# A change to a kernel

A Trainium2 kernel in raw Bass. Each change is traced through the code before it is run; then its result is given, and at the end why.

## The inputs

From the reference program:

~~~python
kernel_name = 'mk_audio_tower_d1_tok_audfeat512_r4_913191'
~~~

The reference program's inputs, by name, type and shape:

~~~text
x: float32 [16, 32, 750]
L0_tok_W_ve: float32 [128, 32]
L0_tok_b_ve: float32 [128]
L0_tok_W_lin: float32 [128, 128]
L0_tok_b_lin: float32 [128]
L0_attn_wq: float32 [128, 128]
L0_attn_bq: float32 [128]
L0_attn_wk: float32 [128, 128]
L0_attn_bk: float32 [128]
L0_attn_wv: float32 [128, 128]
L0_attn_bv: float32 [128]
L0_attn_wg: float32 [128, 128]
L0_attn_bg: float32 [128]
L0_ffn_Wr: float32 [128, 8]
L0_ffn_W1: float32 [8, 128, 512]
L0_ffn_b1: float32 [8, 512]
L0_ffn_W2: float32 [8, 512, 128]
L0_ffn_b2: float32 [8, 128]
~~~

## The kernel

This version passes the check below. Parts that the changes do not touch are left out, as marked.

~~~python
from contextlib import ExitStack
import numpy as np
import concourse.bass as bass
from concourse import mybir
F32 = mybir.dt.float32
BF16 = mybir.dt.bfloat16
I32 = mybir.dt.int32
U32 = mybir.dt.uint32
ALU = mybir.AluOpType
ACT = mybir.ActivationFunctionType
AX_X = mybir.AxisListType.X
B, CH, T, D = 16, 32, 750, 128
H, DH = 8, 16
C = 125
NC = T // C
HALF = NC // 2
N = B * T
E, F, CAP = 8, 512, 1024
FT = F // 128
G = CAP // 128
TILES = N // C
RUN = 4
# ... lines 23 to 25 left out
RSTD_AT = D + E + 1
# ... lines 27 to 35 left out
        self.no, self.pair, self.slot = no, pair, slot
def item(no):
    return Item(no, no // 2, no % 2)
def early(it, n):
    return it is not None and isinstance(it.no, int) and it.no < n
# ... lines 41 to 50 stand in the diff
POWER_AT = {PER_BLOCK * j - 3: j for j in range(1, BLOCKS)}
SPREAD_AT = {PER_BLOCK * j - 2: j for j in range(1, BLOCKS)}
def unit_order():
    order = [("n0", 0), ("n1", 0), ("w", 0), ("r0", 0), ("r1", 0)]
    for n in range(-1, B + 1):
        own, after, before = 0 <= n < B, n + 1 < B, n >= 1
        if after:
# ... lines 58 to 85 stand in the diff
    def laid(a, n):
        return np.zeros((128, n)) if a is None else a
    p = np.arange(128)
# ... lines 89 to 97 stand in the diff
        "lin_bias": laid(lin_bias, 1),
        "router": laid(router, E),
        "centre": np.eye(128) - 1.0 / 128,
        "same_item": (p[:, None] // CH == p[None, :] // CH),
        "eps": np.full((128, 1), EPS),
        "block_mean": (p[:, None] // CH == np.arange(BLOCKS)[None, :]) / 128.0,
# ... lines 104 to 118 stand in the diff
        "k_of": np.broadcast_to(np.arange(1, 4)[None, :], (128, 3)),
# ... lines 120 to 125 stand in the diff
            (np.arange(B)[None, :] * NC + np.arange(NC)[:, None]).reshape(-1)])[None, :],
            (128, (128 + G) * RUN + TILES)),
    }
    at = 0
# ... lines 130 to 134 left out
    return np.ascontiguousarray(np.concatenate(cols, axis=1))
def program(nc, x, w1, b1, w2, b2, consts, bias_row, out):
# ... lines 137 to 142 left out
    with ExitStack() as ctx:
# ... lines 144 to 147 left out
        def sem(name):
            return ctx.enter_context(nc.semaphore(name))
        cst = sb("cst", [128, consts.shape[1]])
        numbers16 = sb("numbers16", [128, (128 + G) * RUN + TILES], BF16)
        def const(name, rows=128):
            at, n = CONSTS[name]
            return cst[0:rows, at:at + n]
# ... lines 155 to 158 left out
        def s1(name, shape, dt=F32):
            return stage1.enter_context(nc.sbuf_tensor(name, shape, dt))
# ... lines 161 to 175 left out
        prod = s1("prod", [128, T])
        var_tok = s1("var_tok", [C, NC, PER_BLOCK])
        rstd_tok = s1("rstd_tok", [C, NC, PER_BLOCK])
        rstd_wide = s1("rstd_wide", [C, NC, PER_BLOCK, CH])
        s_norm = [s1(f"s_norm{k}", [128, T]) for k in range(2)]
# ... lines 181 to 196 stand in the diff
            return stage1.enter_context(nc.psum_tensor(name, shape, F32))
        bank = p1("bank", [128, BANKS, 512])
        ps_score = p1("ps_score", [128, 4, 512])
        embedding_in = sem("embedding_in")
        consts_in = sem("consts_in")
# ... lines 202 to 206 left out
        zeros_set = sem("zeros_set")
# ... lines 208 to 211 left out
        rstd1_done = sem("rstd1_done")
        rstd_spread = sem("rstd_spread")
        normed = sem("normed")
        e_loaded = [sem(f"e_loaded{k}") for k in range(PER_BLOCK)]
        r_loaded = [sem(f"r_loaded{k}") for k in range(PER_BLOCK)]
# ... lines 217 to 228 stand in the diff
        moments2_step = sem("moments2_step")
        rstd2_done = sem("rstd2_done")
        row_done = sem("row_done")
# ... lines 232 to 236 left out
        def chunk(c):
            return slice(c * C, (c + 1) * C)
        def half_of(k):
            return slice(k * HALF * C, (k + 1) * HALF * C)
        def bank_of(unit, no):
            return bank[:, AT[(unit, no)] % BANKS, :]
        def all_steps(step):
            for n in range(-1, B + 2):
                own = n if 0 <= n < B else None
                after = n + 1 if n + 1 < B else None
                before = n - 1 if 1 <= n <= B else None
                last = n - 2 if n >= 2 else None
                step(n, own, after, before, last)
        @block.sync
        def _(sp):
# ... lines 252 to 254 left out
            sp.dma_start(cst[:, FIRST:], consts[:, FIRST:]).then_inc(consts_in, 16)
            for at in (0, 64):
                sp.dma_start(w_raw[at + CH + 1:at + CH + 2, :, :].rearrange("p k d -> p (k d)"),
                             bias_row[:, :]).then_inc(consts_in, 16)
            def load(it):
                j, lo, slot = it // PER_BLOCK, it % PER_BLOCK * CH, it % PER_BLOCK
                mine = slice(lo, lo + CH)
                if it < PER_BLOCK:
                    sp.wait_ge(ones_set, 4 * PER_BLOCK)
                sp.wait_ge(smooth_done, j + 1)
                if j:
                    sp.wait_ge(filled["o1"], it - PER_BLOCK + 1)
                for at in (0, 64):
                    sp.dma_start(r_in[slot][at:at + CH, :], smooth[mine, j, :]).then_inc(r_loaded[slot], 16)
                sp.wait_ge(normed, 2 * j + 2)
                sp.wait_ge(read["r1"], j + 1)
                if j:
                    sp.wait_ge(filled["u2"], it - PER_BLOCK + 1)
# ... lines 273 to 278 left out
            def step(n, own, after, before, last):
# ... lines 280 to 286 left out
                if before is not None:
                    slot = before % 2
                    sp.wait_ge(read["o1"], before + 1)
# ... lines 290 to 293 left out
        def _(pe):
            pe.wait_ge(embedding_in, 16 * 2)
            pe.matmul(bank[:, 1, 0:CH + 1], const("lin_T"), const("ve"), start=True, stop=True)
            pe.matmul(bank[:, 2, 0:E], const("centre"), const("router"), start=True, stop=True).then_inc(setup_pe, 1)
            pe.wait_ge(setup_act, 1)
            pe.matmul(bank[:, 3, 0:CH + 1], const("centre"), we_d[:, :], start=True, stop=True).then_inc(setup_pe, 1)
            pe.wait_ge(setup_act, 2)
            centred = wec_d[:, 0:CH].unsqueeze(1).broadcast_to([D, PER_BLOCK, CH])
            for g in range(PER_BLOCK):
                rows = slice(g * CH, (g + 1) * CH)
                pe.matmul(bank[rows, 0, 0:128], wec_d[:, 0:CH], centred, start=True, stop=True, skip_group_check=True)
                pe.matmul(bank[rows, 0, 128:129], wec_d[:, 0:CH], wec_d[:, CH:CH + 1], start=True, stop=True,
                          skip_group_check=True)
# ... lines 307 to 311 left out
            def projection_weights():
                pe.wait_ge(consts_in, 16 * 3)
# ... lines 314 to 316 left out
            def keep_warm(n):
                for k in range(n):
                    pe.matmul(ps_score[:, 3, :], const("centre"), const("projections"), start=True, stop=True)
            def claim(unit, no):
                at = AT[(unit, no)]
                if at >= BANKS:
                    former, of = ORDER[at - BANKS]
                    if former[0] == "a":
                        pe.wait_ge(gated, batch_no(of, int(former[1])) + 1)
                    else:
                        pe.wait_ge(read[former], of + 1)
                return bank[:, at % BANKS, :]
# ... lines 329 to 376 stand in the diff
                    pe.wait_ge(setup_act, 3)
                    pe.wait_ge(squares_set, 1)
                pe.wait_ge(smooth_done, j + 1)
                for k in range(2):
                    ps = claim(f"n{k}", j)
                    pe.matmul(ps[:, 0:HALF * C], a_blk[:, :], smooth[:, j, half_of(k)], start=True,
                              stop=True).then_inc(filled[f"n{k}"], 1)
            def variance_unit(j):
                pe.wait_ge(read["n1"], j + 1)
                ps = claim("w", j)
# ... lines 387 to 389 left out
                m.then_inc(filled["w"], 1)
            def spread_units(j):
                pe.wait_ge(rstd_spread, j + 1)
                for k in range(2):
                    ps = claim(f"r{k}", j)
# ... lines 395 to 397 left out
                    m.then_inc(filled[f"r{k}"], 1)
            def feature_units(it, k):
                slot = it % PER_BLOCK
                if k == 0:
                    pe.wait_ge(e_loaded[slot], (it // PER_BLOCK + 1) * 64)
                for name, w, at in (("q", 0, 0), ("k", 1, 64)):
                    ps = claim(f"{name}{k}", it)
                    pe.matmul(ps[:, 0:HALF * C], w_raw[at:at + CH + 2, w, :], e_in[slot][at:at + CH + 2, half_of(k)],
                              start=True, stop=True).then_inc(filled[f"{name}{k}"], 1)
# ... lines 407 to 410 left out
            def token_units(it):
                ps = [claim(f"u{k}", it) for k in range(2)]
                for t in range(2):
                    for k, at in enumerate((0, 64)):
                        m = token_unit(it, ps[k], k, t, at)
                        if t:
                            m.then_inc(filled[f"u{k}"], 1)
            def last_tokens_and_gate(it):
                ps = claim("u2", it)
                for k in range(2):
                    m = token_unit(it, ps, 2, k, 0)
                    if k:
                        m.then_inc(filled["u2"], 1)
# ... lines 424 to 443 stand in the diff
                ps = [claim(f"o{k}", it) for k in range(2)]
                for c in range(HALF):
                    for k, at in enumerate((0, 64)):
# ... lines 447 to 456 stand in the diff
            projection_weights()
            variance_unit(0)
            keep_warm(8)
            spread_units(0)
            keep_warm(11)
            pe.wait_ge(setup_act, 4)
            def step(n, own, after, before, last):
                if own is not None:
                    scores(own, 1)
                if after is not None:
                    feature_units(after, 0)
# ... lines 468 to 491 stand in the diff
            act.dma_start(xin[:, 0, :], x_rows[0:128, :]).then_inc(x_in[0], 16)
            for j in range(1, BLOCKS):
                act.dma_start(xin[:, j, :], x_rows[j * 128:(j + 1) * 128, :]).then_inc(x_in[j], 16)
            act.wait_ge(setup_pe, 1)
            act.activation(we_d[:, 0:CH], bank[:, 1, 0:CH], ACT.Copy, scale=0.5 * ALPHA)
            act.activation(we_d[:, CH:CH + 1], bank[:, 1, CH:CH + 1], ACT.Identity, bias=const("lin_bias"))
            act.copy(o_rhs[:, D:D + E], bank[:, 2, 0:E]).then_inc(setup_act, 1)
            act.wait_ge(setup_pe, 2)
            act.copy(wec_d[:, :], bank[:, 3, 0:CH + 1]).then_inc(setup_act, 1)
# ... lines 501 to 503 left out
            act.activation(b_eps[:, :], bank[0:C, 2, 0:1], ACT.Identity, bias=const("eps", C),
                           scale=1.0 / D).then_inc(setup_act, 1)
            act.wait_ge(setup_pe, 4)
            act.copy(h_w[0:CH + 1, :], ps_score[0:CH + 1, 0, 0:D + E])
            act.copy(h_w[64:64 + CH + 1, :], ps_score[64:64 + CH + 1, 0, 0:D + E])
            act.wait_ge(setup_pe, 5)
            for at in (0, 64):
                i = act.copy(w_raw[at:at + CH + 1, :, :].rearrange("p k d -> p (k d)"), ps_score[at:at + CH + 1, 1, :])
# ... lines 512 to 527 stand in the diff
                    act.wait_ge(rows_out[it % 2], it // 2 * 16)
                act.wait_ge(filled[f"o{k}"], it + 1)
                act.copy(row_sb[it % 2][:, k * HALF:(k + 1) * HALF, 0:D + E],
                         bank_of(f"o{k}", it)[0:C, 0:HALF * (D + E)].rearrange("p (c d) -> p c d", d=D + E)
                         ).then_inc(read[f"o{k}"], 1)
            def gates(it):
                if it >= 2:
# ... lines 535 to 550 stand in the diff
            def keep_rstd(j):
                if j >= 2:
                    for k in range(PER_BLOCK):
                        act.wait_ge(e_loaded[k], (j - 1) * 64)
                for k in range(2):
                    act.wait_ge(normed, 2 * j + k + 1)
                    act.copy(rstd_rows[j % 2][:, half_of(k)], bank_of(f"r{k}", j)[:, 0:HALF * C]
                             ).then_inc(read[f"r{k}"], 1)
            def keep_logits(it):
                act.wait_ge(row_done, it + 1)
# ... lines 561 to 581 stand in the diff
            fills = 0
            for k in range(PER_BLOCK):
                for part in (e_in[k][CH:CH + 2, :], e_in[k][64 + CH:64 + CH + 2, :], r_in[k][CH:CH + 1, :],
                             r_in[k][64 + CH:64 + CH + 1, :]):
                    if fills:
                        pool.wait_ge(ones_set, fills)
# ... lines 588 to 616 stand in the diff
                    pool.wait_ge(rows_out[it % 2], it // 2 * 16)
                pool.tensor_tensor(row_sb[it % 2][:, :, RSTD_AT], moments2[:, :, 1], const("half", C)[:, 0:NC],
# ... lines 619 to 639 stand in the diff
            dve.memset(keep9[:, :], 1.0 - ALPHA)
            dve.memset(diff[:, 0:1], 0.0).then_inc(diff_done, 1)
            def smooth_diff(j):
# ... lines 643 to 645 left out
                dve.tensor_tensor(diff[:, 1:T], xin[:, j, 1:T], xin[:, j, 0:T - 1], ALU.subtract).then_inc(diff_done, 1)
            def smooth_forward(j):
                dve.wait_ge(diff_done, 2 * j + 2)
                dve.tensor_scalar(last_diff[:, :], diff[:, T - 1:T], 1.0 / ALPHA, None, ALU.mult).then_inc(diff_done, 1)
                if j:
                    dve.wait_ge(smooth_done, j)
                dve.tensor_tensor_scan(fwd[:, :], keep9[:, :], diff[:, :], 0.0, ALU.mult, ALU.add).then_inc(fwd_done, 1)
# ... lines 653 to 660 left out
            def norm_products(j):
                dve.wait_ge(setup_act, 3)
                if j:
                    dve.wait_ge(filled["w"], j)
                dve.wait_ge(smooth_done, j + 1)
                for k in range(2):
                    dve.wait_ge(filled[f"n{k}"], j + 1)
                    dve.scalar_tensor_tensor(prod[:, half_of(k)], bank_of(f"n{k}", j)[:, 0:HALF * C], a_twice[:, 0:1],
                                             smooth[:, j, half_of(k)], ALU.add, ALU.mult).then_inc(read[f"n{k}"], 1)
# ... lines 670 to 681 stand in the diff
                                rstd_tok[:, :, :].rearrange("p c b -> p (c b)").unsqueeze(2)
                                .broadcast_to([C, NC * PER_BLOCK, CH])).then_inc(rstd_spread, 1)
            def norm_rows(j):
                if j >= 2:
                    for k in range(PER_BLOCK):
                        dve.wait_ge(e_loaded[k], (j - 1) * 64)
                for k in range(2):
# ... lines 689 to 705 stand in the diff
                    dve.wait_ge(gate_done, it + 1)
# ... lines 707 to 735 stand in the diff
                                       products[:, :, :].rearrange("p v m -> p (v m)"), 0.0, ALU.mult,
# ... lines 737 to 744 stand in the diff
                                  bank_of(f"u{k}", it)[0:C, :].rearrange("p (t d) -> p t d", t=2)[:, :, 0:D],
                                  const("k_decay", C).unsqueeze(1).broadcast_to([C, 2, D]),
                                  ALU.mult).then_inc(keys_read, 1)
            def norm_stats(it, k):
                src = row_sb[it % 2]
                dve.wait_ge(read[f"o{k}"], it + 1)
                for c in range(k * HALF, (k + 1) * HALF):
                    i = dve.bn_stats(stats2[:, c, :], src[:, c, 0:D])
                i.then_inc(stats2_done, 1)
            def norm_moments(it):
                dve.wait_ge(stats2_done, 2 * it + 2)
                if it:
                    dve.wait_ge(row_done, it)
                for c in range(NC):
                    i = dve.bn_aggr(moments2[:, c, :], stats2[:, c, :])
                i.then_inc(moments2_step, 1)
                dve.wait_ge(moments2_step, 2 * it + 1)
                dve.tensor_scalar(moments2[:, :, 1], moments2[:, :, 1], EPS, None, ALU.add).then_inc(moments2_step, 1)
            def finish_rows(it):
                row = row_sb[it % 2]
                dve.wait_ge(rstd2_done, it + 1)
                dve.scalar_tensor_tensor(row[:, :, MEAN_AT], moments2[:, :, 0], -1.0, row[:, :, RSTD_AT],
                                         ALU.mult, ALU.mult)
                dve.tensor_tensor(row[:, :, D:D + E], row[:, :, D:D + E],
                                  row[:, :, RSTD_AT].unsqueeze(2).broadcast_to([C, NC, E]), ALU.mult
                                  ).then_inc(row_done, 1)
# ... lines 771 to 775 left out
            dve.tensor_tensor(a_blk[:, :], bank[:, 0, 0:128], const("same_item"), ALU.mult).then_inc(squares_set, 1)
# ... lines 777 to 779 left out
            variances(0)
            smooth_backward(1)
            smooth_sum(1)
            spread_rstd(0)
            norm_rows(0)
            def step(n, own, after, before, last):
# ... lines 786 to 818 stand in the diff
                    spread_rstd(POWER_AT[n])
            all_steps(step)
# ... lines 821 to 955 left out
        def _(pe):
# ... lines 957 to 967 left out
            with pe.Fori(0, ROUNDS // UNROLL) as i:
                for j in range(UNROLL):
                    r = i * UNROLL + j
                    pe.wait_ge(thresholds_set, r + 1)
                    pe.matmul(banks[5][:, 0:3], const("same_expert"), const("sign_base"), start=True, stop=False,
                              skip_group_check=True)
                    pe.wait_ge(counted_act, r + 1)
                    pe.matmul(banks[5][:, 1:3], const("same_expert"), sign_sums[:, :], start=False, stop=False,
                              skip_group_check=True)
                    pe.wait_ge(counted_dve, r + 1)
                    pe.matmul(banks[5][:, 0:2], const("same_twice"), counts[:, :], start=False, stop=True,
                              skip_group_check=True).then_inc(totals_done, 1)
            pe.wait_ge(rows_ranked, 1)
            pe.matmul(banks[4][:, 0:1], const("earlier_row"), sure_rank[:, T - 1:T], start=True, stop=True)
            pe.matmul(banks[4][:, 1:2], const("earlier_row"), band_rank[:, T - 1:T], start=True, stop=False,
                      skip_group_check=True)
            pe.matmul(banks[4][:, 1:2], const("same_expert"), sure_rank[:, T - 1:T], start=False, stop=True,
                      skip_group_check=True).then_inc(offsets_done, 1)
# ... lines 986 to 1317 left out
~~~

## The check

Each version is built for the chip and then run in the instruction-level simulator with its race detector on. The run must end, and the outputs must be finite and agree with the reference within bounds. A version can fail by a data race, a semaphore race, a deadlock, NaN or inf, wrong values, a read of memory that it has not written, or a refusal by the build. The simulator fills memory that was never written with NaN and refuses most reads of bytes that still belong to an earlier tile. The race detector takes semaphore waits and drains, with what follows from them, as order. Queue order serves between TensorE's matmuls and transposes, except in the row-tile case below; on another engine it does not order a compute instruction's write after an earlier compute instruction's read, whatever the distance. It also counts as data races, when nothing orders them, two engines on one PSUM bank and 32-partition quadrant, reads included; two matmuls from different row tiles of one tiling mode into one bank and quadrant; and two Pool instructions in which different Q7 cores both read or both write the same 16 partitions, the cores being counted from each operand's start partition. A wait on an engine's compute instruction covers its earlier compute instructions. Most reads of SBUF or PSUM bytes last written under another tensor's name are refused, padding included.

## Change 1, to the kernel above

~~~diff
--- before.py
+++ after.py
@@ -41,10 +41,8 @@
 BANKS = 4
 BLOCKS = 4
 PER_BLOCK = B // BLOCKS
-SUB = 64
-SUBS = (slice(0, SUB), slice(SUB, C))
-BATCH = NC // 2
-STATES = 2 * NC - 1
+BATCH = 2
+BATCHES = NC // BATCH
 SMOOTH_AT = {PER_BLOCK * j - 6: j for j in range(2, BLOCKS)}
 NORM_AT = {PER_BLOCK * j - 5: j for j in range(1, BLOCKS)}
 VARIANCE_AT = {PER_BLOCK * j - 4: j for j in range(1, BLOCKS)}
@@ -58,28 +56,30 @@
             order += [("q0", n + 1), ("k0", n + 1), ("q1", n + 1), ("k1", n + 1)]
         if n in SPREAD_AT:
             order += [("r0", SPREAD_AT[n]), ("r1", SPREAD_AT[n])]
-        if before:
-            order += [("o0", n - 1), ("o1", n - 1)]
+        if own:
+            order += [("a0", n)]
+        if after:
+            order += [("u0", n + 1), ("u1", n + 1), ("u2", n + 1), ("g0", n + 1), ("g1", n + 1)]
         if n in VARIANCE_AT:
             order += [("w", VARIANCE_AT[n])]
         if own:
-            order += [("a00", n), ("a01", n)]
+            order += [("a1", n)]
         if after:
-            order += [("u0", n + 1), ("u1", n + 1), ("u2", n + 1), ("g0", n + 1), ("g1", n + 1)]
+            order += [("s", n + 1)]
+        if before:
+            order += [("o0", n - 1), ("o1", n - 1)]
         if n in NORM_AT:
             order += [("n0", NORM_AT[n]), ("n1", NORM_AT[n])]
         if own:
-            order += [("a10", n), ("a11", n)]
-        if after:
-            order += [("s0", n + 1), ("s1", n + 1)]
+            order += [("a2", n)]
     return order
 ORDER = unit_order()
 AT = {u: k for k, u in enumerate(ORDER)}
 UNITS = sorted({u for u, _ in ORDER if u[0] != "a"})
 def batch_no(it_no, b):
-    return it_no * 2 + b
-def tiles_of(b):
-    return range((1 - b) * BATCH, (2 - b) * BATCH)
+    return it_no * BATCHES + b
+def first_of(b):
+    return NC - BATCH * (b + 1)
 CONSTS = {}
 FIRST = D + CH + 1 + 1 + E + 128 + 128 + 1 + 4 + 128
 def constants(lin_T=None, ve=None, lin_bias=None, router=None, projections=None):
@@ -89,9 +89,6 @@
     head = p // DH
     gamma = 1.0 - 2.0 ** (-5.0 - head.astype(np.float64))
     i = np.arange(C)
-    local = np.where(p < SUB, p, p - SUB)
-    sizes = np.array([s.stop - s.start for s in SUBS])
-    hop = gamma[:, None] ** sizes[(STATES - 1 - np.arange(STATES)) % 2][None, :]
     parts = {
         "lin_T": laid(lin_T, D),
         "ve": laid(ve, CH + 1),
@@ -104,15 +101,12 @@
         "ident": np.eye(128),
         "projections": laid(projections, 4 * D),
         "ones": np.ones((128, 128)),
-        "mask": ((local[:, None, None] >= np.arange(SUB)[None, None, :]) * gamma[None, ::DH, None] ** local[:, None, None]
-                 ).reshape(128, H * SUB),
-        "gate_decay": gamma[:, None] ** (-local[None, :C]) / np.sqrt(DH),
-        "k_decay": gamma[None, :] ** local[:, None],
-        "state_decay": np.broadcast_to((hop * (np.arange(STATES) > 0))[:, None, :], (128, 32, STATES)
-                                       ).reshape(128, 32 * STATES),
-        "pair_decay": ((head[:, None, None] % 2 == np.arange(32)[None, :, None] // DH) * hop[:, None, :]
-                       ).reshape(128, 32 * STATES),
-        "parity": head[:, None] % 2 == np.arange(2)[None, :],
+        "mask": ((p[:, None, None] >= i[None, None, :]) * gamma[None, ::DH, None] ** p[:, None, None]).reshape(128, H * C),
+        "gate_decay": gamma[:, None] ** (-i[None, :]) / np.sqrt(DH),
+        "k_decay": gamma[None, :] ** p[:, None],
+        "state_decay": np.where(np.arange(NC - 1)[None, None, :] > 0, gamma[:, None, None] ** C,
+                                np.zeros((128, 32, NC - 1))).reshape(128, 32 * (NC - 1)),
+        "pair_decay": (head[:, None] % 2 == np.arange(32)[None, :] // DH) * gamma[:, None] ** C,
         "same_expert": (p[:, None] % E == p[None, :] % E),
         "earlier_row": (p[:, None] % E == p[None, :] % E) & (p[:, None] // E < p[None, :] // E),
         "expert_of": (p[:, None] % E == np.arange(E)[None, :]),
@@ -120,6 +114,7 @@
         "same_twice": 2.0 * (p[:, None] % E == p[None, :] % E),
         "sign_base": np.broadcast_to(np.array([0, T - DVE_PART, T])[None, :], (128, 3)),
         "partition": p[:, None],
+        "parity": head[:, None] % 2 == np.arange(2)[None, :],
         "half": np.full((128, NC * PER_BLOCK), -0.5),
         "numbers": np.broadcast_to(np.concatenate([
             np.repeat(np.arange(128), RUN), np.repeat(np.arange(G), RUN),
@@ -181,16 +176,16 @@
         rstd_rows = [s1(f"rstd_rows{k}", [128, T]) for k in range(2)]
         e_in = [s1(f"e_in{k}", [98, T]) for k in range(PER_BLOCK)]
         r_in = [s1(f"r_in{k}", [97, T]) for k in range(PER_BLOCK)]
-        q = s1("q", [D, 2, NC, 2 * SUB])
-        q_pair = s1("q_pair", [D, 2, 2, NC, 2 * SUB])
+        q = [s1(f"q{k}", [D, T]) for k in range(2)]
+        q_pair = [s1(f"q_pair{k}", [D, 2, T]) for k in range(2)]
         k_feat = [s1(f"k_feat{k}", [D, T]) for k in range(2)]
         k_tok = s1("k_tok", [C, NC, D])
-        v_split = s1("v_split", [C, 2, NC, 2 * D])
-        gate = s1("gate", [D, 2, NC, 2 * SUB])
-        prob = [s1(f"prob{k}", [C, H // 2, BATCH, 2, SUB]) for k in range(2)]
-        attn = [s1(f"attn{k}", [D, NC, 2 * SUB]) for k in range(2)]
-        products = s1("products", [D, 32, STATES])
-        state = [s1(f"state{k}", [D, 32, STATES]) for k in range(2)]
+        v_split = [s1(f"v_split{k}", [C, NC, 2 * D]) for k in range(2)]
+        gate = [s1(f"gate{k}", [D, T]) for k in range(2)]
+        prob = [s1(f"prob{k}", [C, H // 2, BATCH, 2, C]) for k in range(2)]
+        attn = [s1(f"attn{k}", [D, T]) for k in range(2)]
+        products = s1("products", [D, 32, NC - 1])
+        state = [s1(f"state{k}", [D, 32, NC - 1]) for k in range(2)]
         stats2 = s1("stats2", [C, NC, 6])
         moments2 = s1("moments2", [C, NC, 2])
         def p1(name, shape):
@@ -217,12 +212,12 @@
         filled = {u: sem(f"filled_{u}") for u in UNITS}
         read = {u: sem(f"read_{u}") for u in UNITS}
         keys_read = sem("keys_read")
-        paired = sem("paired")
         valued = sem("valued")
         gated = sem("gated")
         scored = sem("scored")
-        masked = sem("masked")
-        state_step = sem("state_step")
+        low_masked = sem("low_masked")
+        high_copied = sem("high_copied")
+        high_masked = sem("high_masked")
         state_done = sem("state_done")
         gate_done = sem("gate_done")
         stats2_done = sem("stats2_done")
@@ -329,48 +324,43 @@
             def scores(it, b):
                 no = batch_no(it, b)
                 if b == 0:
-                    pe.wait_ge(paired, 2 * it + 2)
                     pe.wait_ge(read["k1"], it + 1)
                 if no:
-                    pe.wait_ge(masked, no)
-                for t, c in enumerate(tiles_of(b)):
-                    for half, sub in enumerate(SUBS):
-                        for g in range(4):
-                            rows = slice(32 * g, 32 * g + 32)
-                            m = pe.matmul(ps_score[sub, g, t * 128:(t + 1) * 128],
-                                          k_feat[it % 2][rows, c * C + sub.start:c * C + sub.stop],
-                                          q_pair[rows, it % 2, :, c, half * SUB:(half + 1) * SUB],
-                                          start=True, stop=True, skip_group_check=True)
+                    pe.wait_ge(low_masked, no)
+                    pe.wait_ge(high_copied, no)
+                for t in range(BATCH):
+                    mine = chunk(first_of(b) + t)
+                    for g in range(4):
+                        rows = slice(32 * g, 32 * g + 32)
+                        m = pe.matmul(ps_score[0:C, g, t * 2 * C:(t + 1) * 2 * C], k_feat[it % 2][rows, mine],
+                                      q_pair[it % 2][rows, :, mine], start=True, stop=True, skip_group_check=True)
                 m.then_inc(scored, 1)
             def values(it, b):
                 no = batch_no(it, b)
-                out = [claim(f"a{b}{half}", it) for half in range(2)]
+                out = claim(f"a{b}", it)
                 if b == 0:
                     pe.wait_ge(state_done, it + 1)
                     for k in range(3):
                         pe.wait_ge(read[f"u{k}"], it + 1)
-                begun = [False, False]
-                for t, c in enumerate(tiles_of(b)):
-                    for half in range(2):
-                        m = STATES - 1 - 2 * c - half
-                        if m < 0:
-                            continue
+                begun = False
+                for t in range(BATCH):
+                    c = first_of(b) + t
+                    if c == NC - 1:
+                        continue
+                    for g in range(4):
+                        rows = slice(32 * g, 32 * g + 32)
+                        pe.matmul(out[rows, t * C:(t + 1) * C], state[it % 2][rows, :, NC - 2 - c],
+                                  q[it % 2][rows, chunk(c)], start=not begun, stop=False, skip_group_check=True)
+                    begun = True
+                pe.wait_ge(low_masked, no + 1)
+                pe.wait_ge(high_masked, no + 1)
+                for t in range(BATCH):
+                    for e in range(2):
                         for g in range(4):
                             rows = slice(32 * g, 32 * g + 32)
-                            pe.matmul(out[half][rows, t * SUB:(t + 1) * SUB], state[it % 2][rows, :, m],
-                                      q[rows, it % 2, c, half * SUB:(half + 1) * SUB],
-                                      start=not begun[half], stop=False, skip_group_check=True)
-                        begun[half] = True
-                pe.wait_ge(masked, no + 1)
-                for t, c in enumerate(tiles_of(b)):
-                    for e in range(2):
-                        for half, sub in enumerate(SUBS):
-                            for g in range(4):
-                                rows = slice(32 * g, 32 * g + 32)
-                                m = pe.matmul(out[half][rows, t * SUB:(t + 1) * SUB],
-                                              v_split[sub, it % 2, c, e * D + 32 * g:e * D + 32 * g + 32],
-                                              prob[no % 2][sub, g, t, e, :],
-                                              start=False, stop=(e == 1), skip_group_check=True)
+                            m = pe.matmul(out[rows, t * C:(t + 1) * C],
+                                          v_split[it % 2][:, first_of(b) + t, e * D + 32 * g:e * D + 32 * g + 32],
+                                          prob[no % 2][:, g, t, e, :], start=False, stop=(e == 1), skip_group_check=True)
                 m.then_inc(valued, 1)
             def norm_units(j):
                 if j == 0:
@@ -424,20 +414,17 @@
                     pe.matmul(claim(f"g{k}", it)[:, 0:HALF * C], w_raw[64:64 + CH + 2, 3, :],
                               e_in[it % PER_BLOCK][64:64 + CH + 2, half_of(k)],
                               start=True, stop=True).then_inc(filled[f"g{k}"], 1)
-            def state_units(it):
-                ps = [claim(f"s{half}", it) for half in range(2)]
+            def state_unit(it):
                 pe.wait_ge(keys_read, it * 3 + 3)
                 pe.wait_ge(read["u2"], it + 1)
-                for m in range(STATES):
-                    c, half = divmod(STATES - m, 2)
-                    sub = SUBS[half]
-                    v = v_split[sub, it % 2, c, :].rearrange("p (a d) -> p a d", d=DH)
+                ps = claim("s", it)
+                for c in range(NC - 1, 0, -1):
+                    at = (NC - 1 - c) * 32
+                    v = v_split[it % 2][:, c, :].rearrange("p (a d) -> p a d", d=DH)
                     for g in range(4):
-                        i = pe.matmul(ps[half][g * 32:(g + 1) * 32, m // 2 * 32:m // 2 * 32 + 32],
-                                      k_tok[sub, c, g * 32:(g + 1) * 32], v[:, 2 * g:2 * g + 10:9, :],
-                                      start=True, stop=True, skip_group_check=True)
-                    if m >= STATES - 2:
-                        i.then_inc(filled[f"s{half}"], 1)
+                        m = pe.matmul(ps[g * 32:(g + 1) * 32, at:at + 32], k_tok[:, c, g * 32:(g + 1) * 32],
+                                      v[:, 2 * g:2 * g + 10:9, :], start=True, stop=True, skip_group_check=True)
+                m.then_inc(filled["s"], 1)
             def output_units(it):
                 slot = it % PER_BLOCK
                 pe.wait_ge(r_loaded[slot], (it // PER_BLOCK + 1) * 32)
@@ -447,10 +434,10 @@
                         pe.matmul(ps[k][0:C, c * (D + E):(c + 1) * (D + E)],
                                   r_in[slot][at:at + CH + 1, chunk(k * HALF + c)], h_w[at:at + CH + 1, :],
                                   start=(c == 0), stop=False, skip_group_check=True)
-                pe.wait_ge(gated, batch_no(it, 1) + 1)
+                pe.wait_ge(gated, batch_no(it, BATCHES - 1) + 1)
                 for k in range(2):
                     for c in range(HALF):
-                        m = pe.matmul(ps[k][0:C, c * (D + E):(c + 1) * (D + E)], attn[it % 2][:, k * HALF + c, 0:C],
+                        m = pe.matmul(ps[k][0:C, c * (D + E):(c + 1) * (D + E)], attn[it % 2][:, chunk(k * HALF + c)],
                                       o_rhs[:, :], start=False, stop=True, skip_group_check=True)
                     m.then_inc(filled[f"o{k}"], 1)
             norm_units(0)
@@ -468,24 +455,30 @@
                     feature_units(after, 1)
                 if n in SPREAD_AT:
                     spread_units(SPREAD_AT[n])
-                if before is not None:
-                    output_units(before)
+                if own is not None:
+                    values(own, 0)
+                if n < 0:
+                    keep_warm(4)
+                if own is not None:
+                    scores(own, 2)
+                if after is not None:
+                    token_units(after)
+                    last_tokens_and_gate(after)
                 if n in VARIANCE_AT:
                     variance_unit(VARIANCE_AT[n])
                 if own is not None:
-                    values(own, 0)
+                    values(own, 1)
                 if n < 0:
-                    keep_warm(8)
+                    keep_warm(4)
                 if after is not None:
                     scores(after, 0)
-                    token_units(after)
-                    last_tokens_and_gate(after)
+                    state_unit(after)
+                if before is not None:
+                    output_units(before)
                 if n in NORM_AT:
                     norm_units(NORM_AT[n])
                 if own is not None:
-                    values(own, 1)
-                if after is not None:
-                    state_units(after)
+                    values(own, 2)
             all_steps(step)
         @block.scalar
         def _(act):
@@ -512,16 +505,21 @@
             i.then_inc(setup_act, 1)
             def features(it, k):
                 act.wait_ge(filled[f"q{k}"], it + 1)
-                if k == 0:
-                    if it >= 2:
-                        act.wait_ge(valued, batch_no(it - 1, 0))
-                    else:
-                        act.wait_ge(zeros_set, 4)
-                act.copy(q[:, it % 2, k * HALF:(k + 1) * HALF, 0:C],
-                         bank_of(f"q{k}", it)[:, 0:HALF * C].rearrange("p (c i) -> p c i", i=C)
-                         ).then_inc(read[f"q{k}"], 1)
+                if k == 0 and it >= 2:
+                    act.wait_ge(valued, batch_no(it - 1, 0))
+                src = bank_of(f"q{k}", it)[:, 0:HALF * C]
+                for e in range(2):
+                    act.activation(q_pair[it % 2][:, e, half_of(k)], src, ACT.Copy, scale=const("parity")[:, e:e + 1])
+                act.copy(q[it % 2][:, half_of(k)], src).then_inc(read[f"q{k}"], 1)
                 act.wait_ge(filled[f"k{k}"], it + 1)
                 act.copy(k_feat[it % 2][:, half_of(k)], bank_of(f"k{k}", it)[:, 0:HALF * C]).then_inc(read[f"k{k}"], 1)
+            def copy_scores(it, b):
+                no = batch_no(it, b)
+                act.wait_ge(scored, no + 1)
+                if no >= 2:
+                    act.wait_ge(valued, no - 1)
+                act.copy(prob[no % 2][:, 2:4, :, :, :].rearrange("p g t e i -> p g (t e i)"),
+                         ps_score[0:C, 2:4, 0:BATCH * 2 * C]).then_inc(high_copied, 1)
             def rows(it, k):
                 if k == 0 and it >= 2:
                     act.wait_ge(h2_out[it % 2], it // 2 * 16)
@@ -535,16 +533,18 @@
                     act.wait_ge(gated, batch_no(it - 1, 0))
                 for k in range(2):
                     act.wait_ge(filled[f"g{k}"], it + 1)
-                    act.activation(gate[:, it % 2, k * HALF:(k + 1) * HALF, 0:C],
-                                   bank_of(f"g{k}", it)[:, 0:HALF * C].rearrange("p (c i) -> p c i", i=C),
+                    act.activation(gate[it % 2][:, half_of(k)], bank_of(f"g{k}", it)[:, 0:HALF * C],
                                    ACT.Silu).then_inc(read[f"g{k}"], 1)
             def values_out(it, k):
-                if k == 0 and it >= 2:
-                    act.wait_ge(valued, batch_no(it - 1, 0))
+                if k == 0:
+                    if it >= 2:
+                        act.wait_ge(valued, batch_no(it - 1, 0))
+                    else:
+                        act.wait_ge(zeros_set, it + 1)
                 act.wait_ge(keys_read, it * 3 + k + 1)
                 first = NC - 2 - 2 * k
                 src = bank_of(f"u{k}", it)[0:C, :].rearrange("p (t g e d) -> p t g e d", t=2, e=2, d=DH)
-                dst = v_split[:, it % 2, first:first + 2, :].rearrange("p t (w g e d) -> p t w g e d", w=2, e=2, d=DH)
+                dst = v_split[it % 2][:, first:first + 2, :].rearrange("p t (w g e d) -> p t w g e d", w=2, e=2, d=DH)
                 for e in range(2):
                     i = act.copy(dst[:, :, e, :, e, :], src[:, :, 4:8, e, :])
                 i.then_inc(read[f"u{k}"], 1)
@@ -561,21 +561,27 @@
                 act.copy(logits[:, :, it * E:(it + 1) * E], row_sb[it % 2][:, :, D:D + E]).then_inc(logits_kept, 1)
             keep_rstd(0)
             def step(n, own, after, before, last):
+                if own is not None:
+                    copy_scores(own, 1)
                 if after is not None:
                     features(after, 0)
                     features(after, 1)
                 if n in SPREAD_AT:
                     keep_rstd(SPREAD_AT[n])
+                if own is not None:
+                    copy_scores(own, 2)
+                if after is not None:
+                    values_out(after, 0)
+                    values_out(after, 1)
+                    values_out(after, 2)
+                    gates(after)
+                if after is not None:
+                    copy_scores(after, 0)
                 if last is not None:
                     keep_logits(last)
                 if before is not None:
                     rows(before, 0)
                     rows(before, 1)
-                if after is not None:
-                    values_out(after, 0)
-                    values_out(after, 1)
-                    values_out(after, 2)
-                    gates(after)
             all_steps(step)
         @block.gpsimd
         def _(pool):
@@ -588,29 +594,26 @@
                     pool.memset(part, 1.0).then_inc(ones_set, 1)
                     fills += 1
             pool.wait_ge(ones_set, fills)
-            pool.memset(q[:, :, :, C:], 0.0).then_inc(zeros_set, 1)
-            pool.memset(q_pair[:, :, :, :, C:].rearrange("p a e c i -> p (a e c) i"), 0.0).then_inc(zeros_set, 1)
-            pool.memset(gate[:, :, :, C:], 0.0).then_inc(zeros_set, 1)
-            pool.memset(v_split[:, :, :, :], 0.0).then_inc(zeros_set, 1)
-            def pair_queries(it, k):
-                pool.wait_ge(read[f"q{k}"], it + 1)
-                if k == 0:
-                    if it >= 2:
-                        pool.wait_ge(scored, batch_no(it - 1, 0))
-                    else:
-                        pool.wait_ge(consts_in, 16 * 3)
-                for e in range(2):
-                    i = pool.tensor_scalar(q_pair[:, it % 2, e, k * HALF:(k + 1) * HALF, 0:C],
-                                           q[:, it % 2, k * HALF:(k + 1) * HALF, 0:C], const("parity")[:, e:e + 1], None,
-                                           ALU.mult)
-                i.then_inc(paired, 1)
-            def first_rstd(j):
-                pool.wait_ge(read["w"], j + 1)
-                if j:
-                    pool.wait_ge(rstd_spread, j)
-                pool.tensor_tensor(rstd_tok[:, :, :].rearrange("p c b -> p (c b)"),
-                                   var_tok[:, :, :].rearrange("p c b -> p (c b)"), const("half", C), ALU.pow
-                                   ).then_inc(rstd1_done, 1)
+            for k in range(2):
+                pool.memset(v_split[k][:, :, :], 0.0).then_inc(zeros_set, 1)
+            def mask_high(it, b):
+                no = batch_no(it, b)
+                if no == 0:
+                    pool.wait_ge(consts_in, 16 * 3)
+                pool.wait_ge(high_copied, no + 1)
+                high = prob[no % 2][:, 2:4, :, :, :].rearrange("p g t e i -> p g t (e i)")
+                pool.tensor_tensor(high, high, const("mask", C).rearrange("p (g i) -> p g i", g=4)[:, 2:4, :].unsqueeze(2)
+                                   .broadcast_to([C, 2, BATCH, 2 * C]), ALU.mult).then_inc(high_masked, 1)
+            def first_rstd(j, pieces=range(3)):
+                if 0 in pieces:
+                    pool.wait_ge(read["w"], j + 1)
+                    if j:
+                        pool.wait_ge(rstd_spread, j)
+                n = NC // 3
+                for k in pieces:
+                    pool.tensor_tensor(rstd_tok[:, k * n:(k + 1) * n, :].rearrange("p c b -> p (c b)"),
+                                       var_tok[:, k * n:(k + 1) * n, :].rearrange("p c b -> p (c b)"),
+                                       const("half", C)[:, 0:n * PER_BLOCK], ALU.pow).then_inc(rstd1_done, 1)
             def second_rstd(it):
                 pool.wait_ge(moments2_step, 2 * it + 2)
                 if it >= 2:
@@ -619,21 +622,29 @@
                                    ALU.pow).then_inc(rstd2_done, 1)
             def decay_gate(it):
                 pool.wait_ge(read["g1"], it + 1)
-                g = gate[:, it % 2, :, 0:C]
+                g = gate[it % 2][:, :].rearrange("p (c i) -> p c i", i=C)
                 pool.tensor_tensor(g, g, const("gate_decay").unsqueeze(1).broadcast_to([D, NC, C]),
                                    ALU.mult).then_inc(gate_done, 1)
             pool.wait_ge(consts_in, 16 * 3)
             first_rstd(0)
             def step(n, own, after, before, last):
-                if after is not None:
-                    pair_queries(after, 0)
-                    pair_queries(after, 1)
-                if n in POWER_AT:
-                    first_rstd(POWER_AT[n])
+                j = POWER_AT.get(n)
+                if own is not None:
+                    mask_high(own, 1)
+                if j:
+                    first_rstd(j, (0,))
+                if last is not None:
+                    second_rstd(last)
+                if own is not None:
+                    mask_high(own, 2)
+                if j:
+                    first_rstd(j, (1,))
                 if after is not None:
                     decay_gate(after)
-                if before is not None:
-                    second_rstd(before)
+                if after is not None:
+                    mask_high(after, 0)
+                if j:
+                    first_rstd(j, (2,))
             all_steps(step)
         @block.vector
         def _(dve):
@@ -670,12 +681,12 @@
             def variances(j):
                 dve.wait_ge(filled["w"], j + 1)
                 if j:
-                    dve.wait_ge(rstd1_done, j)
+                    dve.wait_ge(rstd1_done, 3 * j)
                 dve.tensor_scalar(var_tok[:, :, :].rearrange("p c b -> p (c b)"),
                                   bank_of("w", j)[0:C, 0:NC * PER_BLOCK], b_eps[:, 0:1], None, ALU.add
                                   ).then_inc(read["w"], 1)
             def spread_rstd(j):
-                dve.wait_ge(rstd1_done, 1 + j)
+                dve.wait_ge(rstd1_done, 3 * (1 + j))
                 if j:
                     dve.wait_ge(filled["r1"], j)
                 dve.tensor_copy(rstd_wide[:, :, :, :].rearrange("p c b s -> p (c b) s"),
@@ -689,17 +700,15 @@
                     dve.wait_ge(filled[f"r{k}"], j + 1)
                     dve.tensor_tensor(s_norm[j % 2][:, half_of(k)], bank_of(f"r{k}", j)[:, 0:HALF * C],
                                       smooth[:, j, half_of(k)], ALU.mult).then_inc(normed, 1)
-            def mask_scores(it, b):
+            def mask_low(it, b):
                 no = batch_no(it, b)
                 dve.wait_ge(scored, no + 1)
                 if no >= 2:
                     dve.wait_ge(valued, no - 1)
-                for lo in (0, 2):
-                    i = dve.tensor_tensor(prob[no % 2][:, lo:lo + 2, :, :, :].rearrange("p g t e i -> p g t (e i)"),
-                                          ps_score[0:C, lo:lo + 2, 0:BATCH * 128].rearrange("p g (t i) -> p g t i", t=BATCH),
-                                          const("mask", C).rearrange("p (g i) -> p g i", g=4)[:, lo:lo + 2, :].unsqueeze(2)
-                                          .broadcast_to([C, 2, BATCH, 128]), ALU.mult)
-                i.then_inc(masked, 1)
+                dve.tensor_tensor(prob[no % 2][:, 0:2, :, :, :].rearrange("p g t e i -> p g t (e i)"),
+                                  ps_score[0:C, 0:2, 0:BATCH * 2 * C].rearrange("p g (t i) -> p g t i", t=BATCH),
+                                  const("mask", C).rearrange("p (g i) -> p g i", g=4)[:, 0:2, :].unsqueeze(2)
+                                  .broadcast_to([C, 2, BATCH, 2 * C]), ALU.mult).then_inc(low_masked, 1)
             def gated_out(it, b):
                 no = batch_no(it, b)
                 if b == 0:
@@ -707,29 +716,18 @@
                     if it >= 2:
                         dve.wait_ge(filled["o1"], it - 1)
                 dve.wait_ge(valued, no + 1)
-                first = AT[(f"a{b}0", it)] % BANKS
-                lo, hi = tiles_of(b).start, tiles_of(b).stop
-                to = attn[it % 2][:, lo:hi, :].rearrange("p t (h i) -> p t h i", h=2)
-                by = gate[:, it % 2, lo:hi, :].rearrange("p t (h i) -> p t h i", h=2)
-                if first + 1 < BANKS:
-                    i = dve.tensor_tensor(to, bank[:, first:first + 2, 0:BATCH * SUB].rearrange("p h (t i) -> p t h i", i=SUB),
-                                          by, ALU.mult)
-                else:
-                    for half in range(2):
-                        ps = bank_of(f"a{b}{half}", it)[:, 0:BATCH * SUB].rearrange("p (t i) -> p t i", i=SUB)
-                        i = dve.tensor_tensor(to[:, :, half, :], ps, by[:, :, half, :], ALU.mult)
-                i.then_inc(gated, 1)
+                mine = slice(first_of(b) * C, (first_of(b) + BATCH) * C)
+                dve.tensor_tensor(attn[it % 2][:, mine], bank_of(f"a{b}", it)[:, 0:BATCH * C], gate[it % 2][:, mine],
+                                  ALU.mult).then_inc(gated, 1)
             def states(it):
+                dve.wait_ge(filled["s"], it + 1)
                 if it:
                     dve.wait_ge(state_done, it)
-                for half in (1, 0):
-                    n = NC - 1 + half
-                    dve.wait_ge(filled[f"s{half}"], it + 1)
-                    dve.tensor_tensor(products[:, :, 1 - half::2],
-                                      bank_of(f"s{half}", it)[:, 0:n * 32].rearrange("p (m v) -> p v m", v=32),
-                                      const("pair_decay").rearrange("p (v m) -> p v m", v=32)[:, :, 1 - half::2],
-                                      ALU.mult).then_inc(read[f"s{half}"], 1)
-                dve.wait_ge(read["s0"], it + 1)
+                dve.tensor_tensor(products[:, :, :],
+                                  bank_of("s", it)[:, 0:(NC - 1) * 32].rearrange("p (m v) -> p v m", v=32),
+                                  const("pair_decay").unsqueeze(2).broadcast_to([D, 32, NC - 1]),
+                                  ALU.mult).then_inc(read["s"], 1)
+                dve.wait_ge(read["s"], it + 1)
                 if it >= 2:
                     dve.wait_ge(valued, batch_no(it - 1, 0))
                 dve.tensor_tensor_scan(state[it % 2][:, :, :].rearrange("p v m -> p (v m)"), const("state_decay"),
@@ -737,8 +735,7 @@
                                        ALU.add).then_inc(state_done, 1)
             def keys(it, k):
                 if k == 0 and it:
-                    for half in range(2):
-                        dve.wait_ge(filled[f"s{half}"], it)
+                    dve.wait_ge(filled["s"], it)
                 dve.wait_ge(filled[f"u{k}"], it + 1)
                 first = NC - 2 - 2 * k
                 dve.tensor_tensor(k_tok[:, first:first + 2, :],
@@ -786,33 +783,38 @@
                 j = SMOOTH_AT.get(n)
                 if own is not None:
                     states(own)
-                    mask_scores(own, 1)
+                    mask_low(own, 1)
                 if last is not None:
-                    finish_rows(last)
+                    norm_stats(last, 0)
+                    norm_stats(last, 1)
+                    norm_moments(last)
                 if j:
                     smooth_diff(j)
                 if n in SPREAD_AT:
                     norm_rows(SPREAD_AT[n])
-                if j:
-                    smooth_forward(j)
-                if n in VARIANCE_AT:
-                    variances(VARIANCE_AT[n])
                 if own is not None:
                     gated_out(own, 0)
+                if own is not None:
+                    mask_low(own, 2)
                 if after is not None:
                     for k in range(3):
                         keys(after, k)
-                    mask_scores(after, 0)
+                if n in VARIANCE_AT:
+                    variances(VARIANCE_AT[n])
+                if j:
+                    smooth_forward(j)
+                if last is not None:
+                    finish_rows(last)
+                if own is not None:
+                    gated_out(own, 1)
+                if after is not None:
+                    mask_low(after, 0)
                 if n in NORM_AT:
                     norm_products(NORM_AT[n])
-                if before is not None:
-                    norm_stats(before, 0)
-                    norm_stats(before, 1)
-                    norm_moments(before)
                 if j:
                     smooth_backward(j)
                 if own is not None:
-                    gated_out(own, 1)
+                    gated_out(own, 2)
                 if j:
                     smooth_sum(j)
                 if n in POWER_AT:
~~~

### Trace

**Step 1. The hunks, in order.**
- Constants and order: `SUB`, `SUBS` and `STATES` go. `BATCH = 2` and `BATCHES = 3` arrive. `unit_order` now has a0, a1, a2 and one "s". "o0/o1" follow "s", and "n0/n1" follow "o1".
- Const table: mask, gate_decay, k_decay, state_decay and pair_decay are rebuilt for 125-row chunks, and parity moves.
- Buffers: q, q_pair, v_split and gate become two slots each. prob, attn, products and state are reshaped.
- Semaphores: `paired`, `masked` and `state_step` go. `low_masked`, `high_copied` and `high_masked` come.
- PE: scores, values, `state_unit`, the gated wait of `output_units`, and the step order.
- ACT: parity copies in `features`, `copy_scores`, slot waits, step order.
- Pool: two memsets, `mask_high`, `first_rstd` in three pieces, step order.
- DVE: rstd1 counts times 3, `mask_low`, `gated_out`, `states`, `keys`, step order.

**Step 2. Const table.** state_decay is (128, 32, 5): 0 at m = 0, gamma^125 elsewhere. pair_decay carries gamma^125. Query chunk 4 against key chunk 5 gives C + p - i through k_decay, pair_decay and gate_decay, which is consistent. Names of the FIRST group keep their order. ACT now reads `const("parity")` with no wait of its own on `consts_in`. It has passed `act.wait_ge(setup_pe, 5)`. PE's `projection_weights` begins with `pe.wait_ge(consts_in, 16 * 3)`, and the matmuls whose results ACT then copies out of ps_score follow it. The exact increments (314 to 316) are left out, but the `w_raw` copies out of ps_score can only come from there.

**Step 3. Scores and masks.** Columns per bank are 2 × 250 = 500, within 512. Row tile g writes bank g only, so different row tiles use different banks. DVE reads banks 0 and 1 and ACT reads banks 2 and 3. PE overwrites them only after `low_masked` ≥ no and `high_copied` ≥ no. The batch sequence per step is 3n+1, 3n+2, 3n+3, which is monotone. A prob slot is freed by `valued` ≥ no-1. `mask_high` works in place after `high_copied`, and PE waits on `high_masked`. All Pool operands there start at partition 0. No gap appears.

**Step 4. Values.** For b = 0, `first_of` is 4. Chunk 4 runs the state matmuls with start=True in each quadrant, and chunk 5 is skipped. Are columns 125 to 249 stale? The Trainium skill's PSUM page says a first matmul clears the bits of the whole bank on its quadrants, so chunk 5's first matmul overwrites. State row tile g writes only quadrant g, so no two row tiles of that mode share a bank and quadrant.

**Step 5. Slots.** `features(it)` with it ≥ 2 waits `valued` ≥ 3(it-1), so item it-2's scores and values are over. v_split slot k is zeroed before use: `act.wait_ge(zeros_set, it + 1)`. k_tok is rewritten after `filled["s"]` ≥ it. The e_in slots are still covered by `filled["o1"]`, which PE reaches after that item's g matmuls.

**Step 6. rstd pieces.** Each `first_rstd` makes three increments. `spread_rstd` waits 3(1+j) and `variances` waits 3j, so the counts agree.

**Step 7. Does the claim order match PE's issue order?** PE issues q0 k0 q1 k1, (r0 r1), a0, u0 u1 u2 g0 g1, (w), a1, s, o0 o1, (n0 n1), a2. The list is the same, so bank numbers agree.

**Step 8. Claims in an ordinary step (15 units, 4 banks).**
- g0 takes a0's bank: `gated_out(own, 0)` precedes `keys` on DVE.
- g1 takes u0's: keys(after, 0), then `values_out`.
- a1 takes u1's, s takes u2's, o0 and o1 take g0's and g1's, and a2 takes a1's.
- The next q0 takes s's, which `states(own)` reads at the start of the next DVE step, with nothing before it needing q0.

These all make progress.

**Step 9. Claims in a spread or variance step.** r0 takes q0's, u1 takes r0's, w takes u1's and o1 takes w's (at n = 0, where there are no o units, the next q0 does). The readers (`keep_rstd`, `variances`) come before anything that needs the claimant.

**Step 10. Claims in a norm step.** `NORM_AT` has n = -1, 3 and 7. At n = -1 there are no o units: the order ends u2, g0, g1, s, n0, n1. n0 takes u2's bank and n1 takes g0's, both read by ACT.

At n = 3, with j = 2, `before` is true. The order runs a1(3), s(4), o0(2), o1(2), n0(2), n1(2), a2(3). With s at position x, n1 is at x+4, so its former unit is s of item 4. n0's former is a1(3), which `gated_out(3, 1)` releases earlier on DVE. For n1, `claim` issues `pe.wait_ge(read["s"], 5)`.

**Step 11. Who raises `read["s"]` to 5?** Only `states(it)` does, with `.then_inc(read["s"], 1)`, once per item. The fifth is `states(4)`, at the head of DVE step 4 (`states(own)`). In step 3 DVE first reaches `norm_products(NORM_AT[n])`, which for k = 1 does `dve.wait_ge(filled["n1"], 3)`. The third `filled["n1"]` comes from the very matmul behind PE's claim. PE therefore waits for DVE step 4, while DVE in step 3 waits for PE. Could another increment help? "s" has one reader, and `norm_products` has no other source for n1.

The old order put n0/n1 before s0/s1 of the same step, so this edge did not exist.

**Step 12. Anything earlier?** Steps -1 to 2 show no unordered access in the printed lines. The SBUF total cannot be formed from them.

**Step 13. Weighing.** The cycle at n = 3 (PE on `read["s"]`, DVE on `filled["n1"]`) holds on every schedule, since both queues are in order. The run should stop there with PE and DVE blocked, and ACT, Pool and sync behind them. The forecast is a deadlock.

Verdict before the run: it deadlocks (chance of passing: 3 in 100).

### Result

The version deadlocked.

~~~text
DeadlockException: Deadlock detected!
simulate(): machine quiescent with 43 timeline(s) still parked — deadlock:
  core 0 I-1104: parked on SemWait { wait: SyncWait { sync_type: semaphore, id: 155, ant_name: Some("read_s"), wait_mode: sem_ge_imm, wait_value: Some(5), wait_reg: None }, receive_overhead_ns: 29 }
  core 0 I-144: parked on SemWait { wait: SyncWait { sync_type: semaphore, id: 172, ant_name: Some("row_done"), wait_mode: sem_ge_imm, wait_value: Some(3), wait_reg: None }, receive_overhead_ns: 0 }
  core 0 I-3429: parked on SemWait { wait: SyncWait { sync_type: semaphore, id: 163, ant_name: Some("scored"), wait_mode: sem_ge_imm, wait_value: Some(14), wait_reg: None }, receive_overhead_ns: 4 }
[cut]
~~~

## Trying a fix

Steps 10 and 11 found it: `read_s` parked at 5 is PE's `claim("n1", 2)` at n = 3, while `norm_products(2)` blocks `states(4)`. The waits `row_done` 3 and `scored` 14 belong to step 4 work. The norm units must precede "s" in both orders.

~~~diff
--- before.py
+++ after.py
@@ -65,10 +65,10 @@
         if own:
             order += [("a1", n)]
+        if n in NORM_AT:
+            order += [("n0", NORM_AT[n]), ("n1", NORM_AT[n])]
         if after:
             order += [("s", n + 1)]
         if before:
             order += [("o0", n - 1), ("o1", n - 1)]
-        if n in NORM_AT:
-            order += [("n0", NORM_AT[n]), ("n1", NORM_AT[n])]
         if own:
             order += [("a2", n)]
@@ -473,9 +473,10 @@
                 if after is not None:
                     scores(after, 0)
+                if n in NORM_AT:
+                    norm_units(NORM_AT[n])
+                if after is not None:
                     state_unit(after)
                 if before is not None:
                     output_units(before)
-                if n in NORM_AT:
-                    norm_units(NORM_AT[n])
                 if own is not None:
                     values(own, 2)
~~~

At n = 3 and 7, n0 and n1 now follow u2 and g0, and s follows g1, all read by ACT in that step. o1 and a2 follow n0 and n1, which `norm_products` reads before `gated_out(own, 2)`. At n = -1, n0 and n1 follow u1 and u2, and k1 of item 1 follows s of item 0, read at the head of DVE step 0. Both orders match. The main risk is a later fault in left-out lines that the deadlock hid. Chance of passing: 80 in 100.

The patched version passed the check.

The run bears out the cause and the reordering cures the fault: `read["s"]` no longer stands in n1's way, and no wait was added. It was not run on a chip. The word "must" was too strong, even with DVE's order as it is. By the printed code, with o0 and o1 moved ahead of "s" in both orders the norm units could stay behind "s", as n1 would then reuse o0's bank, which ACT reads in that step (not run). Before a1 in both orders would also do, as n1 would then reuse u2's bank (not run). The patch gives up only the change's placing of the norm units behind "s", o0 and o1.

## Why change 1 failed

The rule is that two in-order queues may not each wait on work queued behind the other's wait, and it comes from the code. Before the change n0 and n1 stood ahead of s0 and s1, and n1 reused the bank of u2, which ACT reads. The Trainium skill's page on debugging hangs lists an unsatisfiable set of semaphore waits as a cause, so a chip would hang too (not run).

The trace in hindsight. The forecast of a deadlock was right, and steps 10 and 11 decided it. Step 2 rested partly on left-out lines, since the `setup_pe` increments after the second are not printed, and step 12 left the SBUF total unformed. The patched version leaves those places as they were, so its pass answers both doubts for the simulator.

To carry over. When a change reorders units that rotate through a few PSUM banks, recompute each unit's former occupant in every special step, and check that its reader is not queued behind a wait on the new claimant's own result, or on anything else that is queued behind the claim.
